# Hand-synchronised attention plus RWKV-style FFN kernel: ordering the reuse of the score-tile ring between evacuation and 32×32 transposes on the Vector engine

A Trainium2 kernel in raw Bass, reviewed for correctness before it was run.

## The reference

~~~python
import numpy as np
import jax
import jax.numpy as jnp
def _softmax(x, axis=-1):
    return jax.nn.softmax(x, axis=axis)
def _gelu(x):
    return jax.nn.gelu(x, approximate=True)
def _silu(x):
    return jax.nn.silu(x)
def _sigmoid(x):
    return jax.nn.sigmoid(x)
def _layernorm(x, axis=-1, eps=1e-05):
    m = jnp.mean(x, axis=axis, keepdims=True)
    v = jnp.var(x, axis=axis, keepdims=True)
    return (x - m) / jnp.sqrt(v + eps)
def _scatter_add(tgt, idx, src, axis=0):
    return tgt.at[idx].add(src)
def _segment_sum(src, seg, n):
    return jax.ops.segment_sum(src, seg, n)
kernel_name = 'mk_seq_postln_d1_jaxref_r8_a45d28'
def setup_inputs(seed: int=0):
    np.random.seed(seed)
    _w = jnp.asarray
    def _L0_attn_setup():
        import jax, jax.numpy as jnp
        import numpy as np
        HEADS = 16
        DIM_HEAD = 64
        EPS = 1e-08
        key = jax.random.key(seed)
        ks = jax.random.split(key, 5)
        B, N, D = (2, 256, 128)
        inner = HEADS * DIM_HEAD
        return {'x': jax.random.normal(ks[0], (B, N, D), jnp.float32), 'Wq': jax.random.normal(ks[1], (D, inner), jnp.float32) * D ** (-0.5), 'Wkv': jax.random.normal(ks[2], (D, 2 * inner), jnp.float32) * D ** (-0.5), 'Wo': jax.random.normal(ks[3], (inner, D), jnp.float32) * inner ** (-0.5), 'bo': jax.random.normal(ks[4], (D,), jnp.float32) * 0.02}
    _L0_attn_in = _L0_attn_setup()
    def _L0_ffn_setup():
        import jax, jax.numpy as jnp
        import numpy as np
        DIM = 128
        def _reference_tuple_inner(x, W_r, W_k, W_v, mu_r, mu_k):
            B, T, C = x.shape
            x_prev = jnp.concatenate([jnp.zeros((B, 1, C), x.dtype), x[:, :-1, :]], axis=1)
            xr = mu_r * x + (1.0 - mu_r) * x_prev
            xk = mu_k * x + (1.0 - mu_k) * x_prev
            r = jax.nn.sigmoid(jnp.einsum('btc,dc->btd', xr, W_r))
            k = jnp.einsum('btc,dc->btd', xk, W_k)
            k_act = jnp.square(jax.nn.relu(k))
            out = r * jnp.einsum('btc,dc->btd', k_act, W_v)
            new_state = x[:, -1, :]
            return (out, new_state)
        key = jax.random.key(seed)
        ks = jax.random.split(key, 6)
        B, T, C = (8, 256, DIM)
        x = jax.random.normal(ks[0], (B, T, C), dtype=jnp.float32)
        s = 1.0 / np.sqrt(C)
        W_r = jax.random.uniform(ks[1], (C, C), jnp.float32, -s, s)
        W_k = jax.random.uniform(ks[2], (C, C), jnp.float32, -s, s)
        W_v = jax.random.uniform(ks[3], (C, C), jnp.float32, -s, s)
        mu_r = jax.random.uniform(ks[4], (C,), jnp.float32)
        mu_k = jax.random.uniform(ks[5], (C,), jnp.float32)
        return {'x': x, 'W_r': W_r, 'W_k': W_k, 'W_v': W_v, 'mu_r': mu_r, 'mu_k': mu_k}
    _L0_ffn_in = _L0_ffn_setup()
    _d = {'L0_attn_x': _L0_attn_in['x'], 'L0_attn_Wq': _L0_attn_in['Wq'], 'L0_attn_Wkv': _L0_attn_in['Wkv'], 'L0_attn_Wo': _L0_attn_in['Wo'], 'L0_attn_bo': _L0_attn_in['bo'], 'L0_ffn_W_r': _L0_ffn_in['W_r'], 'L0_ffn_W_k': _L0_ffn_in['W_k'], 'L0_ffn_W_v': _L0_ffn_in['W_v'], 'L0_ffn_mu_r': _L0_ffn_in['mu_r'], 'L0_ffn_mu_k': _L0_ffn_in['mu_k']}
    _x0 = _d['L0_attn_x']
    _d['L0_attn_x'] = jax.random.normal(jax.random.fold_in(jax.random.key(seed), 1), (4, 1024, 128), dtype=_x0.dtype)
    del _x0
    return _d
def reference(L0_attn_x, L0_attn_Wq, L0_attn_Wkv, L0_attn_Wo, L0_attn_bo, L0_ffn_W_r, L0_ffn_W_k, L0_ffn_W_v, L0_ffn_mu_r, L0_ffn_mu_k):
    def _L0_attn_ref(x, Wq, Wkv, Wo, bo):
        import jax, jax.numpy as jnp
        import numpy as np
        HEADS = 16
        DIM_HEAD = 64
        EPS = 1e-08
        B, N, D = x.shape
        H, Dh = (HEADS, DIM_HEAD)
        scale = Dh ** (-0.5)
        q = (x @ Wq).reshape(B, N, H, Dh).transpose(0, 2, 1, 3)
        kv = x @ Wkv
        k = kv[..., :H * Dh].reshape(B, N, H, Dh).transpose(0, 2, 1, 3)
        v = kv[..., H * Dh:].reshape(B, N, H, Dh).transpose(0, 2, 1, 3)
        s = jnp.einsum('bhid,bhjd->bhij', q * scale, k)
        gm = jax.lax.stop_gradient(jnp.max(s, axis=-1, keepdims=True))
        causal_mask = jnp.triu(jnp.ones((N, N), bool), 1)
        p = jnp.where(causal_mask, 0.0, jnp.exp(s - gm))
        num = jnp.einsum('bhij,bhjd->bhid', p, v)
        out = num / (jnp.sum(p, axis=-1, keepdims=True) + EPS)
        out = out.transpose(0, 2, 1, 3).reshape(B, N, H * Dh)
        return out @ Wo + bo
    def _L0_ffn_ref(x, W_r, W_k, W_v, mu_r, mu_k):
        import jax, jax.numpy as jnp
        import numpy as np
        DIM = 128
        def _reference_tuple_inner(x, W_r, W_k, W_v, mu_r, mu_k):
            B, T, C = x.shape
            x_prev = jnp.concatenate([jnp.zeros((B, 1, C), x.dtype), x[:, :-1, :]], axis=1)
            xr = mu_r * x + (1.0 - mu_r) * x_prev
            xk = mu_k * x + (1.0 - mu_k) * x_prev
            r = jax.nn.sigmoid(jnp.einsum('btc,dc->btd', xr, W_r))
            k = jnp.einsum('btc,dc->btd', xk, W_k)
            k_act = jnp.square(jax.nn.relu(k))
            out = r * jnp.einsum('btc,dc->btd', k_act, W_v)
            new_state = x[:, -1, :]
            return (out, new_state)
        return _reference_tuple_inner(x, W_r, W_k, W_v, mu_r, mu_k)[0]
    x = L0_attn_x
    x = _layernorm(x + _L0_attn_ref(x, L0_attn_Wq, L0_attn_Wkv, L0_attn_Wo, L0_attn_bo), axis=-1)
    x = _layernorm(x + _L0_ffn_ref(x, L0_ffn_W_r, L0_ffn_W_k, L0_ffn_W_v, L0_ffn_mu_r, L0_ffn_mu_k), axis=-1)
    return x
_drawn_inputs = setup_inputs
def setup_inputs(seed=0):
    import zlib
    import numpy as np
    out = dict(_drawn_inputs(seed))
    spreads = {}
    factors = {'L0_attn_bo': 2.765, 'L0_ffn_W_r': 3.168, 'L0_ffn_mu_r': 6.253}
    for name, (base, spread) in spreads.items():
        noise = np.random.default_rng([zlib.crc32(name.encode()), seed]).standard_normal(out[name].shape)
        drawn = base * np.exp(spread * noise) if base else spread * noise
        out[name] = jnp.asarray(drawn.astype(out[name].dtype))
    for name, factor in factors.items():
        out[name] = (out[name] * factor).astype(out[name].dtype)
    return out
~~~

## The kernel before

This version failed with a data race:

~~~text
RaceCondition: Single-core race (core 0)
WRITE(tile) without proper synchronization with prior op READ(tile) which is DVE instruction #14, but this WRITE is only synchronized with DVE instructions through #12.
Prior Instruction I-6753 : DVE StreamTranspose wait:S[s_exp]>=1 out=[dt.float32@stage0_set:[[3072, 128], [64, 4], [1, 32]]] in=[dt.float32@tile_set:[[4096, 128], [1, 128]]]  update:S[s_turned]++1
Current Instruction I-6757 : DVE TensorScalarPtr wait:S[s_scores]>=5 out=[dt.float32@tile_set:[[4096, 128], [1, 1024]], dt.float32@neg_max_set:[[4, 128], [1, 1]]] in=[dt.float32@ps_s1_set:[[1024, 128], [1, 1024]], -0.125] op0=AluOpType.mult reverse0=False op1=AluOpType.min reverse1=False apply_transpose=False is_tensor_scalar_addr=False is_scalar_tensor_tensor=False is_tensor_tensor_scan=False negate_second_output=False  update:S[s_evac]++1
~~~

~~~python
from contextlib import ExitStack
import concourse.bass as bass
from concourse import mybir
F32 = mybir.dt.float32
F32R = mybir.dt.float32r
ALU = mybir.AluOpType
ACT = mybir.ActivationFunctionType
P = 128
B, N, C = 4, 1024, 128
HEADS, DH = 16, 64
TILES = N // P
PAIRS = HEADS // 2
ALL_PAIRS = B * PAIRS
SLOTS = 2 * TILES
HALF = N // 2
SCALE = DH ** -0.5
EPS_SUM = 1e-8
EPS_LN = 1e-5
RING = 4
XSLOTS = 2
MASKED = 3.0e38
UNITS = TILES // 2
UNIT_COLS = [(2 * u + 2) * 32 for u in range(UNITS)]
UNIT_AT = [16 * sum(UNIT_COLS[:u]) for u in range(UNITS)]
STAGE_COLS = [16 * UNIT_COLS[2], 16 * UNIT_COLS[3]]
MOVED = 16 * 16
QK = [("q", 0), ("q", 1), ("k", 0), ("k", 1)]
QK0 = [("q", 0), ("k", 0), ("k", 1), ("q", 1)]
QK_AT = {1: (0, 1), 3: (2,), 6: (3,)}
SPLIT_AT = {1: 0, 2: 1, 4: 2, 6: 3}
V_AT = {1: 0, 3: 1}
X_AT = 1
OUT_AT = {6: 0, 7: 1}
NORM_AT = {3: 0, 5: 1}
PV_AT = {0: ((0, 0, (0, 1)), (0, 1, (0, 1, 2, 3))), 2: ((1, 2, (0, 1, 2, 3, 4, 5)),),
         4: ((2, 3, (0, 1, 2, 3)),), 5: ((2, 3, (4, 5, 6, 7)),)}
PV_DONE = {0: 1, 1: 1, 2: 2, 3: 3}
SUMS_AT = 1
MIX_AT = 4
def x_half(p):
    b, r = p // PAIRS + 1, p % PAIRS
    return [(b, r - 1)] if b < B and r in (1, 2) else []
def slot_of(p, t, a):
    return 2 * ((TILES * p + t) % (RING // 2)) + a
def scores_at(p, t, a):
    return (SLOTS * p + 2 * t + a) % NSCORES
NSCORES = 3
NSHARED = 2
TURNS = []
for _p in range(ALL_PAIRS + 1):
    for _t in range(TILES):
        if _p > 0:
            for _k in sorted({_sum for _sum, _u, _js in PV_AT.get(_t, ()) if 0 in _js}):
                TURNS.append(("pv", _p - 1, _k))
        _qk = [("qk", _p + 1, n) for n in QK_AT.get(_t, ()) if _p + 1 < ALL_PAIRS]
        TURNS += _qk[0:1]
        if _t in V_AT and _p < ALL_PAIRS:
            TURNS.append(("v", _p // 2, 2 * (_p % 2) + V_AT[_t]))
        TURNS += _qk[1:]
        if _t == X_AT and _p < ALL_PAIRS:
            TURNS += [("x", b, c) for b, c in x_half(_p)]
        if _t in OUT_AT and _p > 0:
            TURNS.append(("out", _p - 1, OUT_AT[_t]))
BANK = {_turn: n % NSHARED for n, _turn in enumerate(TURNS)}
BANK_BEFORE = {_turn: TURNS[n - NSHARED] for n, _turn in enumerate(TURNS) if n >= NSHARED}
def norms_before(b, half):
    return max(2 * b - 1, 0) if half == 0 else min(2 * b + 2, 2 * B - 1)
def at_least(eng, sem, value):
    if value <= 0:
        return
    eng.wait_ge(sem, value)
def build(nc, x, wq, wkv, wo, bo, w_r, w_k, w_v, mu_r, mu_k, out):
    r_dram = nc.dram_tensor("recips", [2, 2, N], F32).ap()
    with ExitStack() as ctx:
        def sb(name, shape, dt=F32):
            return ctx.enter_context(nc.sbuf_tensor(name, shape, dt))
        def psum(name, shape):
            return ctx.enter_context(nc.psum_tensor(name, shape, F32))
        def sem(name):
            return ctx.enter_context(nc.semaphore(name))
        ident = sb("ident", [P, P])
        xs = sb("xs", [P, XSLOTS, 2, N], F32R)
        ws = sb("ws", [P, 3, 2, N], F32R)
        wos = sb("wos", [P, PAIRS, C])
        qs = sb("qs", [P, 2, 2, N], F32R)
        ks = sb("ks", [P, 2, 2, N], F32R)
        vs = sb("vs", [P, 2, TILES, 2, P])
        tile = sb("tile", [P, RING, N])
        neg_max = sb("neg_max", [P, RING])
        sums = sb("sums", [P, 2, 2, TILES])
        sums_eps = sb("sums_eps", [P, 2, 2, TILES])
        recips = sb("recips_sb", [P, 2, 2, TILES])
        stage = [sb(f"stage{n}", [P, cols]) for n, cols in enumerate(STAGE_COLS)]
        pt = sb("pt", [P, 16 * sum(UNIT_COLS)])
        ot = sb("ot", [P, N])
        rb = sb("rb", [P, N])
        y = sb("y", [P, B * N])
        x1t = sb("x1t", [P, 1 + N])
        full = [x1t[:, 1:1 + HALF], x1t[:, 1 + HALF:1 + N]]
        bo_col = sb("bo_col", [P, 1])
        small = sb("small", [P, 4])
        eps_col = sb("eps_col", [P, 1])
        ffn_t = sb("ffn_t", [P, 3, C])
        stats = sb("stats", [P, TILES, 6])
        mv = [sb(f"mv{n}", [P, TILES, 2]) for n in range(2)]
        dev = [sb(f"dev{n}", [P, TILES]) for n in range(2)]
        rstd = [sb(f"rstd{n}", [P, TILES]) for n in range(2)]
        ps_s = [psum(f"ps_s{n}", [P, N]) for n in range(NSCORES)]
        ps_x = [psum(f"ps_x{n}", [P, HALF]) for n in range(NSHARED)]
        bank4 = [ps_x[0][:, :], ps_x[1][:, :], ps_s[2][:, 0:HALF], ps_s[2][:, HALF:N]]
        def stage_unit(u):
            return stage[u % 2][:, 0:16 * UNIT_COLS[u]].rearrange("p (x b c) -> p x b c", x=4, b=4)
        def pt_unit(u):
            return pt[:, UNIT_AT[u]:UNIT_AT[u] + 16 * UNIT_COLS[u]].rearrange("p (x a c) -> p x a c", x=4, a=4)
        idle = pt[:, UNIT_AT[3]:UNIT_AT[3] + 4 * N]
        x_raw = [idle[:, 0:N]] + [y[:, b * N:(b + 1) * N] for b in range(1, B)]
        w_raw = [idle[:, (1 + n) * N:(2 + n) * N] for n in range(3)]
        w_ffn = pt[:, UNIT_AT[2]:UNIT_AT[2] + 3 * C].rearrange("p (w c) -> p w c", w=3)
        s_ident = sem("s_ident")
        s_x0raw = [sem(f"s_x0raw{c}") for c in range(2)]
        s_xraw = [sem(f"s_xraw{b}") for b in range(B)]
        s_w0raw = [sem(f"s_w0raw{w}") for w in range(3)]
        s_wraw = sem("s_wraw")
        s_bo = sem("s_bo")
        s_small = sem("s_small")
        s_wo = sem("s_wo")
        s_xturned = sem("s_xturned")
        s_xhi = sem("s_xhi")
        s_xlo = sem("s_xlo")
        s_xy = sem("s_xy")
        s_w0hi = sem("s_w0hi")
        s_w0lo = sem("s_w0lo")
        s_whi = sem("s_whi")
        s_wlo = sem("s_wlo")
        s_proj0 = sem("s_proj0")
        s_hi0 = sem("s_hi0")
        s_lo0 = sem("s_lo0")
        s_proj = sem("s_proj")
        s_full = sem("s_full")
        s_qkhi = sem("s_qkhi")
        s_qklo = sem("s_qklo")
        s_vproj = sem("s_vproj")
        s_vs = sem("s_vs")
        s_scores = sem("s_scores")
        s_evac = sem("s_evac")
        s_masked = sem("s_masked")
        s_exp = sem("s_exp")
        s_turned = sem("s_turned")
        s_moved = [sem(f"s_moved{u}") for u in range(UNITS)]
        s_pv = sem("s_pv")
        s_ot = sem("s_ot")
        s_eps = sem("s_eps")
        s_recip = sem("s_recip")
        s_rdram = sem("s_rdram")
        s_rb = sem("s_rb")
        s_norm = sem("s_norm")
        s_out = sem("s_out")
        s_outc = sem("s_outc")
        s_yadd = sem("s_yadd")
        f_mu = sem("f_mu")
        f_yt = sem("f_yt")
        f_stats = sem("f_stats")
        f_mv = sem("f_mv")
        f_dev = sem("f_dev")
        f_rstd = sem("f_rstd")
        f_x1 = sem("f_x1")
        f_x1t = sem("f_x1t")
        f_x1c = sem("f_x1c")
        f_prev = sem("f_prev")
        f_mix = sem("f_mix")
        f_k = sem("f_k")
        f_relu = sem("f_relu")
        f_act = sem("f_act")
        f_r = sem("f_r")
        f_sig = sem("f_sig")
        f_v = sem("f_v")
        f_gate = sem("f_gate")
        f_sum = sem("f_sum")
        f_fin = sem("f_fin")
        f_w = sem("f_w")
        f_wt = sem("f_wt")
        f_wc = sem("f_wc")
        f_stored = sem("f_stored")
        def tokens(cols):
            return cols.rearrange("p (t c) -> p t c", t=TILES)
        x1 = [tokens(tile[:, n, :]) for n in (0, 1)]
        gate = [tokens(tile[:, n, :]) for n in (2, 3)]
        mix_r = [pt[:, n:n + N] for n in (0, UNIT_AT[2])]
        mix_k = [pt[:, n + N:n + 2 * N] for n in (0, UNIT_AT[2])]
        relu = [pt[:, UNIT_AT[3] + n * N:UNIT_AT[3] + (n + 1) * N] for n in (0, 1)]
        fin = [tokens(y[:, b * N:(b + 1) * N]) for b in range(B)]
        block = ctx.enter_context(nc.Block())
        @block.sync
        def _(sp):
            def load_tokens(b, done):
                sp.dma_start(x_raw[b].rearrange("p (t c) -> p t c", t=TILES),
                             x[b, :, :].rearrange("(t p) c -> p t c", p=P)).then_inc(done, 16)
            for c in range(2):
                sp.dma_start(x_raw[0][:, c * HALF:(c + 1) * HALF].rearrange("p (t c) -> p t c", t=4),
                             x[0, c * HALF:(c + 1) * HALF, :].rearrange("(t p) c -> p t c", p=P)
                             ).then_inc(s_x0raw[c], 16)
            sp.dma_start(w_raw[0][:, 2 * P:N], wq[:, 2 * P:N]).then_inc(s_wraw, 16)
            sp.dma_start(w_raw[1][:, 2 * P:N], wkv[:, 2 * P:N]).then_inc(s_wraw, 16)
            sp.dma_start(w_raw[2][:, 2 * P:N], wkv[:, N + 2 * P:2 * N]).then_inc(s_wraw, 16)
            for n, w in enumerate((w_r, w_k, w_v)):
                sp.dma_start(w_ffn[:, n, :], w).then_inc(f_w, 16)
            for b in range(1, B):
                load_tokens(b, s_xraw[b])
            sp.dma_start(wos[:, :, :], wo.rearrange("(a p) c -> p a c", p=P)).then_inc(s_wo, 16)
            sp.dma_start(small[:, 0:1], mu_r.rearrange("(p a) -> p a", a=1)).then_inc(s_small, 16)
            sp.dma_start(small[:, 1:2], mu_k.rearrange("(p a) -> p a", a=1)).then_inc(s_small, 16)
            def move(p, u):
                if p == 0 and u == 2:
                    sp.wait_ge(f_wt, 1)
                if p == 0 and u == 3:
                    sp.wait_ge(s_wlo, 3)
                    sp.wait_ge(s_w0lo, 3)
                at_least(sp, s_pv, 3 * (p - 1) + PV_DONE[u])
                sp.wait_ge(s_turned, SLOTS * p + 4 * u + 4)
                for a in range(4):
                    for b in range(4):
                        sp.dma_start(pt_unit(u)[32 * b:32 * b + 32, :, a, :], stage_unit(u)[32 * a:32 * a + 32, :, b, :]
                                     ).then_inc(s_moved[u], 16)
            def spread_recips(p):
                sp.wait_ge(s_recip, p + 1)
                at_least(sp, s_rb, 32 * (p - 1))
                sp.dma_start(r_dram[p % 2, :, :].rearrange("a (p t) -> p a t", p=P),
                             recips[:, p % 2, :, :]).then_inc(s_rdram, 16)
                sp.wait_ge(s_rdram, 16 * (p + 1))
                at_least(sp, s_norm, 2 * p)
                for a in range(2):
                    sp.dma_start(rb[a * DH:(a + 1) * DH, :], r_dram[p % 2, a, :].partition_broadcast(DH)
                                 ).then_inc(s_rb, 16)
            for p in range(ALL_PAIRS + 1):
                if p > 0:
                    spread_recips(p - 1)
                    move(p - 1, 3)
                if p < ALL_PAIRS:
                    for u in range(3):
                        move(p, u)
            for b in range(B):
                sp.wait_ge(f_fin, b + 1)
                sp.dma_start(out[b, :, :].rearrange("(t p) c -> p t c", p=P), fin[b]).then_inc(f_stored, 16)
            sp.wait_ge(f_stored, 16 * B)
        @block.gpsimd
        def _(pool):
            pool.memset(ident[:, :], 0.0).then_inc(s_ident, 1)
            pool.memset(eps_col[:, :], EPS_LN).then_inc(s_ident, 1)
            pool.memset(x1t[:, 0:1], 0.0).then_inc(s_ident, 1)
            pool.wait_ge(s_ident, 3)
            pool.affine_select(out=ident[:, :], in_=ident[:, :], compare_op=ALU.not_equal, fill=1.0,
                               base=0, pattern=[[-1, P]], channel_multiplier=1).then_inc(s_ident, 1)
            fill = pool.to_reg(MASKED)
            pool.wait_ge(s_wraw, 48)
            for w in range(3):
                pool.tensor_copy(ws[:, w, 0, 2 * P:N], w_raw[w][:, 2 * P:N]).then_inc(s_whi, 1)
                pool.wait_ge(s_whi, w + 1)
                pool.tensor_tensor(ws[:, w, 1, 2 * P:N], w_raw[w][:, 2 * P:N], ws[:, w, 0, 2 * P:N].bitcast(F32),
                                   ALU.subtract).then_inc(s_wlo, 1)
            def split(p, n):
                what, c = QK[n]
                dst = qs if what == "q" else ks
                hi, lo = (dst[:, p % 2, h, c * HALF:(c + 1) * HALF] for h in (0, 1))
                done = 4 * (p - 1) + n
                at_least(pool, s_scores, SLOTS * (p - 1))
                pool.wait_ge(s_full, done + 1)
                pool.tensor_copy(hi, full[n % 2]).then_inc(s_qkhi, 1)
                pool.wait_ge(s_qkhi, done + 1)
                pool.tensor_tensor(lo, full[n % 2], hi.bitcast(F32), ALU.subtract).then_inc(s_qklo, 1)
            def mask(p, t, a):
                slot = 2 * t + a
                block_of = tile[:, slot_of(p, t, a), t * P:(t + 1) * P]
                pool.wait_ge(s_evac, SLOTS * p + slot + 1)
                pool.affine_select(out=block_of, in_=block_of, compare_op=ALU.is_ge, fill=fill, base=0,
                                   pattern=[[-1, P]], channel_multiplier=1).then_inc(s_masked, 1)
            def norm(p, c):
                cols = ot[:, c * HALF:(c + 1) * HALF].rearrange("p (t i) -> p t i", t=4)
                pool.wait_ge(s_ot, 2 * p + c + 1)
                pool.wait_ge(s_rb, 32 * (p + 1))
                pool.tensor_tensor(cols, cols, rb[:, :].rearrange("p (i t) -> p t i", t=TILES)[:, 4 * c:4 * c + 4, :],
                                   ALU.mult).then_inc(s_norm, 1)
            def add_out(p, c):
                b = p // PAIRS
                cols = y[:, b * N + c * HALF:b * N + (c + 1) * HALF]
                pool.wait_ge(s_outc, 2 * p + c + 1)
                pool.tensor_tensor(cols, cols, ot[:, c * HALF:(c + 1) * HALF], ALU.add).then_inc(s_yadd, 1)
            for p in range(ALL_PAIRS + 2):
                for t in range(TILES):
                    if p < ALL_PAIRS:
                        mask(p, t, 0)
                        mask(p, t, 1)
                    if t == 0 and p > 1:
                        add_out(p - 2, 1)
                    if t in NORM_AT and 0 < p <= ALL_PAIRS:
                        norm(p - 1, NORM_AT[t])
                    if t in SPLIT_AT and p + 1 < ALL_PAIRS:
                        split(p + 1, SPLIT_AT[t])
                    if t == 7 and 0 < p <= ALL_PAIRS:
                        add_out(p - 1, 0)
        @block.scalar
        def _(act):
            act.dma_start(w_raw[0][:, 0:2 * P], wq[:, 0:2 * P]).then_inc(s_w0raw[0], 16)
            act.dma_start(w_raw[1][:, 0:2 * P], wkv[:, 0:2 * P]).then_inc(s_w0raw[1], 16)
            act.dma_start(w_raw[2][:, 0:2 * P], wkv[:, N:N + 2 * P]).then_inc(s_w0raw[2], 16)
            act.dma_start(bo_col[:, :], bo.rearrange("(p a) -> p a", a=1)).then_inc(s_bo, 16)
            def high_of_weights(w):
                act.wait_ge(s_w0raw[w], 16)
                act.activation(ws[:, w, 0, 0:2 * P], w_raw[w][:, 0:2 * P], ACT.Copy).then_inc(s_w0hi, 1)
            high_of_weights(0)
            high_of_weights(1)
            for c in range(2):
                act.wait_ge(s_xturned, c + 1)
                act.activation(xs[:, 0, 0, c * HALF:(c + 1) * HALF], ps_s[c][:, 0:HALF], ACT.Copy).then_inc(s_xhi, 1)
            high_of_weights(2)
            for n, (what, c) in enumerate(QK0):
                dst = qs if what == "q" else ks
                act.wait_ge(s_proj0, n + 1)
                act.activation(dst[:, 0, 0, c * HALF:(c + 1) * HALF], bank4[n % 3], ACT.Copy
                               ).then_inc(s_hi0, 1)
                if n == 1:
                    act.wait_ge(s_bo, 16)
                    act.wait_ge(s_xlo, 2)
                    for h in range(2):
                        act.activation(y[:, h * HALF:(h + 1) * HALF], ps_s[h][:, 0:HALF], ACT.Identity,
                                       bias=bo_col[:, 0:1]).then_inc(s_xy, 1)
            act.wait_ge(f_wt, 1)
            act.activation(ffn_t[:, :, :], bank4[3][:, 0:3 * C].rearrange("p (w c) -> p w c", w=3), ACT.Copy
                           ).then_inc(f_wc, 1)
            def take_x(b, c):
                turned = ps_x[BANK["x", b, c]]
                act.wait_ge(s_xturned, 2 * b + c + 1)
                act.activation(xs[:, b % XSLOTS, 0, c * HALF:(c + 1) * HALF], turned[:, :], ACT.Copy
                               ).then_inc(s_xhi, 1)
                act.activation(y[:, b * N + c * HALF:b * N + (c + 1) * HALF], turned[:, :], ACT.Identity,
                               bias=bo_col[:, 0:1]).then_inc(s_xy, 1)
            def deviations(b, half):
                act.wait_ge(f_mv, TILES * norms_before(b, half) + TILES)
                act.activation(dev[half][:, :], mv[half][:, :, 1], ACT.Sqrt, bias=eps_col[:, 0:1]).then_inc(f_dev, 1)
            def tokens_before(b):
                act.wait_ge(f_x1t, b + 1)
                at_least(act, f_mix, 2 * b)
                act.activation(x1t[:, 1:N + 1], ps_s[1][:, :], ACT.Copy).then_inc(f_x1c, 1)
                act.wait_ge(f_x1c, b + 1)
                at_least(act, f_r, 2 * (b - 1))
                for n, mix in enumerate((mix_r, mix_k)):
                    act.activation(mix[b % 2], x1t[:, 0:N], ACT.Copy, scale=small[:, 2 + n:3 + n]
                                   ).then_inc(f_prev, 1)
            def exp_of(p, t, a):
                slot = 2 * t + a
                if t == 0 and a == 0:
                    at_least(act, s_eps, p - 1)
                act.wait_ge(s_masked, SLOTS * p + slot + 1)
                at = slot_of(p, t, a)
                cols = tile[:, at, 0:(t + 1) * P]
                act.activation(cols, cols, ACT.Exp, bias=neg_max[:, at:at + 1], scale=-1.0,
                               accum_out=sums[:, p % 2, a, t:t + 1]).then_inc(s_exp, 1)
            def take_qk(p, n):
                done = 4 * (p - 1) + n
                act.wait_ge(s_proj, done + 1)
                at_least(act, s_qklo, done - 1)
                act.activation(full[n % 2], ps_x[BANK["qk", p, n]][:, :], ACT.Copy).then_inc(s_full, 1)
            def take_v(i, n):
                act.wait_ge(s_vproj, 4 * i + n + 1)
                at_least(act, s_pv, 6 * (i - 1))
                act.activation(vs[:, i % 2, 2 * n:2 * n + 2, :, :],
                               ps_x[BANK["v", i, n]][:, :].rearrange("p (t e c) -> p t e c", t=2, e=2), ACT.Copy
                               ).then_inc(s_vs, 1)
            def take_values(p, k):
                c = min(k, 1)
                lo, hi = ((0, HALF), (HALF, HALF + 2 * P), (HALF + 2 * P, N))[k]
                act.wait_ge(s_pv, 3 * p + k + 1)
                at_least(act, s_yadd, 2 * (p - 1) + c + 1)
                act.activation(ot[:, lo:hi], ps_x[BANK["pv", p, k]][:, lo - c * HALF:hi - c * HALF], ACT.Copy
                               ).then_inc(s_ot, 1)
            def take_out(p, c):
                act.wait_ge(s_out, 2 * p + c + 1)
                act.activation(ot[:, c * HALF:(c + 1) * HALF], ps_x[BANK["out", p, c]][:, :], ACT.Copy
                               ).then_inc(s_outc, 1)
            for p in range(ALL_PAIRS + 1):
                for t in range(TILES):
                    if t == 0 and p > 1:
                        take_out(p - 2, 1)
                    if t == 7 and p > 0:
                        take_out(p - 1, 0)
                    if p + 1 < ALL_PAIRS and t in QK_AT:
                        take_qk(p + 1, QK_AT[t][0])
                    if t in V_AT and p < ALL_PAIRS:
                        take_v(p // 2, 2 * (p % 2) + V_AT[t])
                    if p + 1 < ALL_PAIRS:
                        for n in QK_AT.get(t, ())[1:]:
                            take_qk(p + 1, n)
                    if t == X_AT and p < ALL_PAIRS:
                        for b, c in x_half(p):
                            take_x(b, c)
                    if p < ALL_PAIRS:
                        exp_of(p, t, 0)
                    if t == 5 and p > 0:
                        take_values(p - 1, 2)
                    if p < ALL_PAIRS:
                        exp_of(p, t, 1)
                    if t == 0 and p > 0:
                        take_values(p - 1, 0)
                    if t == 2 and p > 0:
                        take_values(p - 1, 1)
                    if p == ALL_PAIRS and t == SUMS_AT:
                        deviations(0, 0)
                    if p == ALL_PAIRS and t == MIX_AT:
                        act.wait_ge(s_qklo, 4 * (ALL_PAIRS - 1))
                        act.wait_ge(f_mu, 1)
                        tokens_before(0)
            take_out(ALL_PAIRS - 1, 1)
            for b in range(1, B + 1):
                if b < B:
                    deviations(b, 0)
                for c in range(2):
                    act.wait_ge(f_k, 2 * (b - 1) + c + 1)
                    act.activation(relu[(b - 1) % 2][:, c * HALF:(c + 1) * HALF], bank4[c], ACT.Relu
                                   ).then_inc(f_relu, 1)
                for c, bank in enumerate(bank4[2:4]):
                    act.wait_ge(f_r, 2 * (b - 1) + c + 1)
                    act.activation(gate[(b - 1) % 2][:, 4 * c:4 * c + 4, :],
                                   bank.rearrange("p (t c) -> p t c", t=4), ACT.Sigmoid).then_inc(f_sig, 1)
                if b < B:
                    tokens_before(b)
                deviations(b - 1, 1)
        @block.vector
        def _(dve):
            def low_of_weights(w):
                dve.wait_ge(s_w0hi, w + 1)
                dve.tensor_tensor(ws[:, w, 1, 0:2 * P], w_raw[w][:, 0:2 * P], ws[:, w, 0, 0:2 * P].bitcast(F32),
                                  ALU.subtract).then_inc(s_w0lo, 1)
            low_of_weights(0)
            low_of_weights(1)
            for c in range(2):
                cols = slice(c * HALF, (c + 1) * HALF)
                dve.wait_ge(s_xhi, c + 1)
                dve.tensor_tensor(xs[:, 0, 1, cols], ps_s[c][:, 0:HALF], xs[:, 0, 0, cols].bitcast(F32), ALU.subtract
                                  ).then_inc(s_xlo, 1)
            for n, (what, c) in enumerate(QK0):
                dst = qs if what == "q" else ks
                hi, lo = (dst[:, 0, h, c * HALF:(c + 1) * HALF] for h in (0, 1))
                dve.wait_ge(s_hi0, n + 1)
                dve.tensor_tensor(lo, bank4[n % 3], hi.bitcast(F32), ALU.subtract).then_inc(s_lo0, 1)
            low_of_weights(2)
            def low_of_tokens(b, c):
                cols = slice(c * HALF, (c + 1) * HALF)
                dve.wait_ge(s_xy, 2 * b + c + 1)
                dve.tensor_tensor(xs[:, b % XSLOTS, 1, cols], ps_x[BANK["x", b, c]][:, :],
                                  xs[:, b % XSLOTS, 0, cols].bitcast(F32), ALU.subtract).then_inc(s_xlo, 1)
            def evacuate(p, t, a):
                dve.wait_ge(s_scores, SLOTS * p + 2 * t + a + 1)
                at = slot_of(p, t, a)
                dve.tensor_scalar(tile[:, at, :], ps_s[scores_at(p, t, a)][:, :], -SCALE, None, ALU.mult, ALU.min,
                                  accum_out=neg_max[:, at:at + 1]).then_inc(s_evac, 1)
            def turn_tile(p, t, a):
                u = t // 2
                if t % 2 == 0 and a == 0:
                    at_least(dve, s_moved[(u + 2) % UNITS], MOVED * (p + u // 2))
                dve.wait_ge(s_exp, SLOTS * p + 2 * t + a + 1)
                dve.transpose(stage_unit(u)[:, 2 * a + t % 2, :, 0:32 * (t + 1)],
                              tile[:, slot_of(p, t, a), 0:(t + 1) * P].rearrange("p (j b k) -> p b j k", b=4, k=32)
                              ).then_inc(s_turned, 1)
            def recips_of(p):
                dve.wait_ge(s_exp, SLOTS * (p + 1))
                dve.tensor_scalar(sums_eps[:, p % 2, :, :], sums[:, p % 2, :, :], EPS_SUM, None, ALU.add
                                  ).then_inc(s_eps, 1)
                at_least(dve, s_rdram, 16 * (p - 1))
                dve.wait_ge(s_eps, p + 1)
                dve.reciprocal(recips[:, p % 2, :, :], sums_eps[:, p % 2, :, :]).then_inc(s_recip, 1)
            def moments(b, half, src):
                done = TILES * norms_before(b, half)
                for t in range(TILES):
                    dve.bn_stats(stats[:, t, :], src[:, t, :]).then_inc(f_stats, 1)
                for t in range(TILES):
                    dve.wait_ge(f_stats, done + t + 1)
                    dve.bn_aggr(mv[half][:, t, :], stats[:, t, :]).then_inc(f_mv, 1)
            def normed(b, half, dst, src, done):
                n = norms_before(b, half) + 1
                dve.wait_ge(f_dev, n)
                dve.reciprocal(rstd[half][:, :], dev[half][:, :]).then_inc(f_rstd, 1)
                dve.wait_ge(f_rstd, n)
                for t in range(TILES):
                    ins = dve.tensor_scalar(dst[:, t, :], src[:, t, :], mv[half][:, t, 0:1], rstd[half][:, t:t + 1],
                                            ALU.subtract, ALU.mult)
                ins.then_inc(done, 1)
            def first_moments(b):
                dve.wait_ge(f_yt, b + 1)
                moments(b, 0, tokens(ps_s[0][:, :]))
            def mixes(b):
                for n, mix in enumerate((mix_r, mix_k)):
                    dve.wait_ge(f_prev, 2 * b + n + 1)
                    dve.scalar_tensor_tensor(out=mix[b % 2], in0=x1t[:, 1:N + 1], scalar=small[:, n:n + 1],
                                             in1=mix[b % 2], op0=ALU.mult, op1=ALU.add).then_inc(f_mix, 1)
            for p in range(ALL_PAIRS + 1):
                for t in range(TILES):
                    if p < ALL_PAIRS:
                        evacuate(p, t, 0)
                        evacuate(p, t, 1)
                    if t == 0 and p > 0:
                        recips_of(p - 1)
                    if t == X_AT and p < ALL_PAIRS:
                        for b, c in x_half(p):
                            low_of_tokens(b, c)
                    q, u = (p, t - 1) if t > 0 else (p - 1, TILES - 1)
                    if 0 <= q < ALL_PAIRS:
                        turn_tile(q, u, 0)
                        turn_tile(q, u, 1)
                    if p == ALL_PAIRS and t == SUMS_AT:
                        first_moments(0)
                        normed(0, 0, x1[0], tokens(ps_s[0][:, :]), f_x1)
                    if p == ALL_PAIRS and t == MIX_AT:
                        dve.wait_ge(s_small, 32)
                        dve.tensor_scalar(small[:, 2:4], small[:, 0:2], -1.0, 1.0, ALU.mult, ALU.add
                                          ).then_inc(f_mu, 1)
                        mixes(0)
            for b in range(1, B + 1):
                q = (b - 1) % 2
                if b < B:
                    first_moments(b)
                for c in range(2):
                    dve.wait_ge(f_relu, 2 * (b - 1) + c + 1)
                    cols = relu[q][:, c * HALF:(c + 1) * HALF]
                    dve.scalar_tensor_tensor(out=cols, in0=bank4[c], scalar=0.0, in1=cols,
                                             op0=ALU.max, op1=ALU.mult).then_inc(f_act, 1)
                if b < B:
                    normed(b, 0, x1[b % 2], tokens(ps_s[0][:, :]), f_x1)
                for c in range(2):
                    dve.wait_ge(f_sig, 2 * (b - 1) + c + 1)
                    dve.wait_ge(f_v, 2 * (b - 1) + c + 1)
                    part = gate[q][:, 4 * c:4 * c + 4, :]
                    dve.tensor_tensor(part, part, bank4[c].rearrange("p (t c) -> p t c", t=4), ALU.mult
                                      ).then_inc(f_gate, 1)
                dve.wait_ge(f_gate, 2 * b)
                dve.tensor_tensor(gate[q], gate[q], x1[q], ALU.add).then_inc(f_sum, 1)
                dve.wait_ge(f_sum, b)
                moments(b - 1, 1, gate[q])
                if b < B:
                    mixes(b)
                normed(b - 1, 1, fin[b - 1], gate[q], f_fin)
        @block.tensor
        def _(pe):
            mm = nc.tensor.matmul
            turn = nc.tensor.transpose
            terms = ((0, 0), (1, 0), (0, 1))
            pe.wait_ge(s_ident, 4)
            def project_qk(p, what, c, bank, done):
                b, r = divmod(p, PAIRS)
                for m, (wh, xh) in enumerate(terms):
                    ins = mm(bank, ws[:, "qk".index(what), wh, r * P:(r + 1) * P],
                             xs[:, b % XSLOTS, xh, c * HALF:(c + 1) * HALF], start=(m == 0), stop=(m == 2))
                ins.then_inc(done, 1)
            def project_v(i, n, bank):
                b, r = divmod(2 * i, PAIRS)
                for t in range(2):
                    at = slice((2 * n + t) * P, (2 * n + t + 1) * P)
                    for m, (wh, xh) in enumerate(terms):
                        ins = mm(bank[:, 2 * t * P:2 * (t + 1) * P], xs[:, b % XSLOTS, xh, at],
                                 ws[:, 2, wh, r * P:(r + 2) * P], start=(m == 0), stop=(m == 2))
                ins.then_inc(s_vproj, 1)
            def turn_x(b, c, bank):
                for t in range(4):
                    ins = turn(bank[:, t * P:(t + 1) * P], x_raw[b][:, (4 * c + t) * P:(4 * c + t + 1) * P], ident[:, :])
                ins.then_inc(s_xturned, 1)
            for c in range(2):
                pe.wait_ge(s_x0raw[c], 16)
                turn_x(0, c, ps_s[c])
            pe.wait_ge(s_w0lo, 2)
            for n, (what, c) in enumerate(QK0):
                pe.wait_ge(s_xlo, c + 1)
                if n >= 3:
                    pe.wait_ge(s_lo0, n - 2)
                project_qk(0, what, c, bank4[n % 3], s_proj0)
            pe.wait_ge(f_w, 48)
            for n in range(3):
                ins = turn(bank4[3][:, n * C:(n + 1) * C], w_ffn[:, n, :], ident[:, :])
            ins.then_inc(f_wt, 1)
            pe.wait_ge(s_lo0, 4)
            pe.wait_ge(f_wc, 1)
            def drained(unit):
                if unit not in BANK_BEFORE:
                    return
                kind, p, n = BANK_BEFORE[unit]
                if kind == "qk":
                    pe.wait_ge(s_full, 4 * (p - 1) + n + 1)
                elif kind == "v":
                    pe.wait_ge(s_vs, 4 * p + n + 1)
                elif kind == "pv":
                    pe.wait_ge(s_ot, 3 * p + n + 1)
                elif kind == "x":
                    pe.wait_ge(s_xy, 2 * p + n + 1)
                    pe.wait_ge(s_xlo, 2 * p + n + 1)
                else:
                    pe.wait_ge(s_outc, 2 * p + n + 1)
            def scores(p, t):
                if t == 0 and p > 0:
                    pe.wait_ge(s_qklo, 4 * p)
                if p == 0 and t == 0:
                    pe.wait_ge(s_xy, 2)
                at_least(pe, s_evac, SLOTS * p + 2 * t + 2 - NSCORES)
                for c in range(2):
                    for m, (kh, qh) in enumerate(terms):
                        for a in range(2):
                            rows = slice(a * DH, (a + 1) * DH)
                            ins = mm(ps_s[scores_at(p, t, a)][:, c * HALF:(c + 1) * HALF], qs[rows, p % 2, qh, t * P:(t + 1) * P],
                                     ks[rows, p % 2, kh, c * HALF:(c + 1) * HALF], start=(m == 0), stop=(m == 2))
                            if c == 1 and m == 2:
                                ins.then_inc(s_scores, 1)
            def qk_of(p, n):
                b, r = divmod(p, PAIRS)
                unit = ("qk", p, n)
                if p == 2 and n == 0:
                    pe.wait_ge(s_wlo, 3)
                if r == 0 and n == 0:
                    pe.wait_ge(s_xlo, 2 * b + 2)
                drained(unit)
                project_qk(p, *QK[n], ps_x[BANK[unit]][:, :], s_proj)
            def v_of(p, n):
                unit = ("v", p // 2, 2 * (p % 2) + n)
                if p == 0 and n == 0:
                    pe.wait_ge(s_w0lo, 3)
                drained(unit)
                project_v(p // 2, 2 * (p % 2) + n, ps_x[BANK[unit]])
            def values(p, k, u, js):
                bank = ps_x[BANK["pv", p, k]]
                cols = (u % 2) * 2 * P
                final = 2 * u + 1
                if js[0] == 0:
                    pe.wait_ge(s_moved[u], MOVED * (p + 1))
                if js[0] == 0 and u != 1:
                    drained(("pv", p, k))
                pe.wait_ge(s_vs, 4 * (p // 2) + js[-1] // 2 + 1)
                for j in js:
                    second = j == final
                    for a in range(2):
                        moving = pt_unit(u)[:, 2 * a + second:2 * a + 2, :, 32 * j:32 * j + 32]
                        ins = mm(bank[a * DH:(a + 1) * DH, cols + second * P:cols + 2 * P],
                                 vs[:, p // 2 % 2, j, p % 2, a * DH:(a + 1) * DH], moving,
                                 start=(j == 0), stop=(j == final))
                if js[-1] == final and u > 0:
                    ins.then_inc(s_pv, 1)
            def project_out(p, c):
                unit = ("out", p, c)
                pe.wait_ge(s_norm, 2 * p + c + 1)
                if p == 0 and c == 0:
                    pe.wait_ge(s_wo, 16)
                drained(unit)
                mm(ps_x[BANK[unit]][:, :], wos[:, p % PAIRS, :], ot[:, c * HALF:(c + 1) * HALF], start=True, stop=True
                   ).then_inc(s_out, 1)
            def turn_sums(b):
                pe.wait_ge(s_yadd, 2 * PAIRS * (b + 1))
                at_least(pe, f_x1, b)
                for t in range(TILES):
                    ins = turn(ps_s[0][:, t * P:(t + 1) * P], y[:, b * N + t * P:b * N + (t + 1) * P], ident[:, :])
                ins.then_inc(f_yt, 1)
            def turn_normed(b):
                pe.wait_ge(f_x1, b + 1)
                at_least(pe, f_x1c, b)
                for t in range(TILES):
                    ins = turn(ps_s[1][:, t * P:(t + 1) * P], x1[b % 2][:, t, :], ident[:, :])
                ins.then_inc(f_x1t, 1)
            for p in range(ALL_PAIRS + 1):
                for t in range(TILES):
                    if p < ALL_PAIRS:
                        scores(p, t)
                    if p > 0:
                        for k, u, js in PV_AT.get(t, ()):
                            values(p - 1, k, u, js)
                    if p + 1 < ALL_PAIRS and t in QK_AT:
                        qk_of(p + 1, QK_AT[t][0])
                    if t in V_AT and p < ALL_PAIRS:
                        v_of(p, V_AT[t])
                    if p + 1 < ALL_PAIRS:
                        for n in QK_AT.get(t, ())[1:]:
                            qk_of(p + 1, n)
                    if t == X_AT and p < ALL_PAIRS:
                        for b, c in x_half(p):
                            unit = ("x", b, c)
                            drained(unit)
                            pe.wait_ge(s_xraw[b], 16)
                            turn_x(b, c, ps_x[BANK[unit]])
                    if t in OUT_AT and p > 0:
                        project_out(p - 1, OUT_AT[t])
                    if p == ALL_PAIRS and t == SUMS_AT:
                        pe.wait_ge(s_evac, SLOTS * ALL_PAIRS)
                        turn_sums(0)
                    if p == ALL_PAIRS and t == MIX_AT:
                        turn_normed(0)
            for b in range(1, B + 1):
                q = (b - 1) % 2
                if b < B:
                    turn_sums(b)
                if b == 1:
                    pe.wait_ge(s_outc, 2 * ALL_PAIRS)
                    pe.wait_ge(s_ot, 3 * ALL_PAIRS)
                pe.wait_ge(f_mix, 2 * b)
                at_least(pe, f_gate, 2 * (b - 1))
                for c in range(2):
                    mm(bank4[c], ffn_t[:, 1, :], mix_k[q][:, c * HALF:(c + 1) * HALF], start=True, stop=True
                       ).then_inc(f_k, 1)
                at_least(pe, f_sig, 2 * (b - 1))
                for c, bank in enumerate(bank4[2:4]):
                    for t in range(4):
                        ins = mm(bank[:, t * P:(t + 1) * P], mix_r[q][:, (4 * c + t) * P:(4 * c + t + 1) * P],
                                 ffn_t[:, 0, :], start=True, stop=True)
                    ins.then_inc(f_r, 1)
                for c in range(2):
                    pe.wait_ge(f_act, 2 * (b - 1) + c + 1)
                    for t in range(4):
                        ins = mm(bank4[c][:, t * P:(t + 1) * P], relu[q][:, (4 * c + t) * P:(4 * c + t + 1) * P],
                                 ffn_t[:, 2, :], start=True, stop=True)
                    ins.then_inc(f_v, 1)
                if b < B:
                    turn_normed(b)
_INS = ["L0_attn_x", "L0_attn_Wq", "L0_attn_Wkv", "L0_attn_Wo", "L0_attn_bo",
        "L0_ffn_W_r", "L0_ffn_W_k", "L0_ffn_W_v", "L0_ffn_mu_r", "L0_ffn_mu_k"]
def kernel(**inputs):
    import numpy as np
    import concourse.bacc as bacc
    from concourse.bass_utils import run_bass_kernel_spmd
    nc = bacc.Bacc("TRN2", target_bir_lowering=False, num_devices=1)
    arrays, args = {}, []
    for name in _INS:
        a = np.ascontiguousarray(inputs[name])
        arrays[f"in_{name}"] = a
        args.append(nc.dram_tensor(f"in_{name}", a.shape, mybir.dt.from_np(a.dtype), kind="ExternalInput").ap())
    out = nc.dram_tensor("out", (B, N, C), F32, kind="ExternalOutput").ap()
    build(nc, *args, out)
    return run_bass_kernel_spmd(nc, [arrays], core_ids=[0]).results[0]["out"]
~~~

## The change

The kernel streams 32 head pairs through score matmuls, a scaled evacuation with a running min, a causal mask, an exp, a DVE block transpose and quadrant-swapping DMAs that form P-transposed for the value matmuls. The score tiles live in a ring of four slots, so each evacuation overwrites the tile of two steps earlier. The change makes `evacuate` wait until the transpose of that earlier tile has signalled `s_turned`, because issue order on the Vector engine does not count as ordering.

~~~diff
--- before.py
+++ after.py
@@ -447,8 +447,9 @@
                 dve.wait_ge(s_xy, 2 * b + c + 1)
                 dve.tensor_tensor(xs[:, b % XSLOTS, 1, cols], ps_x[BANK["x", b, c]][:, :],
                                   xs[:, b % XSLOTS, 0, cols].bitcast(F32), ALU.subtract).then_inc(s_xlo, 1)
             def evacuate(p, t, a):
+                at_least(dve, s_turned, SLOTS * p + 2 * (t - 2) + a + 1)
                 dve.wait_ge(s_scores, SLOTS * p + 2 * t + a + 1)
                 at = slot_of(p, t, a)
                 dve.tensor_scalar(tile[:, at, :], ps_s[scores_at(p, t, a)][:, :], -SCALE, None, ALU.mult, ALU.min,
                                   accum_out=neg_max[:, at:at + 1]).then_inc(s_evac, 1)
~~~

## The check

The check is the build for the chip, then a run in the instruction-level simulator with its race detector on. The run must end, and the outputs must be finite and agree with the reference within bounds. The ways it can end:

A. it passes
B. a data race: two accesses to the same memory (SBUF, PSUM or DRAM) that nothing orders, a PSUM bank conflict among them
C. a semaphore race: a wait that different increments can meet, or an increment or clear that is not ordered with a wait and can change what the wait sees
D. deadlock or hang: instructions wait on each other for ever, whether the build finds the cycle, the simulator stops, or the run times out
E. NaN or inf turns up in an output or on the way
F. wrong values: finite, but they differ from the reference by more than the check allows
G. a read of memory that was never written or still holds another tile's data, or an access out of bounds
H. the build refuses the kernel: no space, an operand or instruction that the hardware rules do not allow, or a check of the builder such as low-precision accumulation
I. the chip stops the program with an error

## The review, before the run

**The new wait.** `at_least(dve, s_turned, SLOTS * p + 2 * (t - 2) + a + 1)` guards `tile[:, at, :]`.
- `slot_of` repeats every two steps, so the earlier user of the slot is (p, t-2, a). Its transpose is increment number 16p+2(t-2)+a+1, so the value is exact.
- At p=0, t=2, a=0 the wait is for 1, which is the reported pair.
- At p=1, t=0 it is 13, the turn of (0,6,0). At p=1, t=1 it is 15, the turn of (0,7,0).
- At p=0, t<2 the value is at most 0 and is skipped.
- Each awaited turn is issued earlier on DVE, so the wait cannot block itself.
- `neg_max` reuse is covered, since the turn waited on `s_exp`.
- The Trainium skill's Vector engine page agrees that same-engine program order is not enough for a read-after-write; it does not speak of a write-after-read such as this one.

**Checked and found safe.**
- Score banks: `SLOTS * p + 2 * t + 2 - NSCORES` means item n-2 has been evacuated before its bank is rewritten.
- Stage reuse: `s_moved[(u + 2) % UNITS]` at `MOVED * (p + u // 2)` names the other unit on the same stage buffer. Sixteen DMAs of 16 give 256 per unit and pair.
- `pt` reuse: `3 * (p - 1) + PV_DONE[u]` matches three `s_pv` increments per pair.
- Shared PSUM banks: `TURNS` matches the PE issue order. `drained` uses 4 per pair for qk, 4 per i for v, 3 per pair for pv and 2 for out.
- `full`, `qs`/`ks`, `vs` and `xs`: the waits on `s_qklo`, `s_scores`, `s_pv` and `s_xturned` hold.
- Transpose layout: pt[32b+k, x, a, 32j+i] holds query 32a+i and key 128j+32b+k, which `values` reads correctly.
- PSUM start flags: u=0 closes before u=1 clears the bank, and u=3 uses its own turn of a bank.
- Deadlock: no cycle found through SP `spread_recips`, `move(p-1,3)`, `move(p,0..2)` and the turns.
- Build: the diff adds only waits to a kernel that already built.

**Doubtful: unwritten stage columns.** For even t, the last 32 columns of each x row are not written on first use, yet `move` copies them. `values` never reads them, because j=final uses only x=2a+1. NaN is carried but not consumed.

**Least trusted: `ot` between ACT and Pool.** `take_values(p, k)` runs for k=0,1,2 and each call ends in `.then_inc(s_ot, 1)`, so `s_ot` rises by three per pair. `drained` (`3 * p + n + 1`) and the tail (`3 * ALL_PAIRS`) agree. But `norm` has `pool.wait_ge(s_ot, 2 * p + c + 1)`, which counts two per pair.

For p=0, c=1 the wait is for 2, met by k=0 and k=1. `norm(0,1)` reads and writes `ot[:, 512:1024]`, while `take_values(0,2)`, the third increment, writes `ot[:, 768:1024]`. The need is 3.

Nothing else orders the two accesses:
- Pool reaches `norm(0,1)` at loop 1, t=5, after `mask(1,5,1)`, which waits for `evac(1,5,1)`. That evacuation knows PE only through `scores(1,5)` and ACT only through `exp(1,3,1)`.
- ACT runs `take_values(0,2)` after `exp_of(1,5,0)`. It needs `s_pv >= 3`, from `values(0,2,3,(4,5,6,7))`, which PE issues after `scores(1,5)`.
- `s_rb` follows `recips_of(0)` at loop 1, t=0, and says nothing about the values.

If ACT goes first, Pool's access is unsynchronised with that write. If Pool goes first, it reads unwritten columns and ACT's later write conflicts with it. Later pairs are worse: p=1, c=0 waits for 3, already reached by pair 0. The new `s_turned` wait lets the run get past the first report, and this one should come next. The wait should be 3p+1 for c=0 and 3p+3 for c=1.

A report of a read of unwritten memory could come first if Pool wins and the simulator stops on the multiply.

A 2%, B 84%, C 1%, D 3%, E 5%, F 2%, G 2%, H 0.5%, I 0.5%

Forecast: B.

## The result

The version read memory that it had not written, or went out of bounds.

~~~text
RuntimeError: Attempt to read data for sbuf tensor stage0 (id: 18) accessed memory that's partially uninitialized
~~~

## The repair

A later version passed the same check. Against the failing version:

~~~diff
--- before.py
+++ after.py
@@ -146,6 +146,7 @@
         s_masked = sem("s_masked")
         s_exp = sem("s_exp")
         s_turned = sem("s_turned")
+        s_gaps = sem("s_gaps")
         s_moved = [sem(f"s_moved{u}") for u in range(UNITS)]
         s_pv = sem("s_pv")
         s_ot = sem("s_ot")
@@ -210,6 +211,8 @@
             sp.dma_start(small[:, 0:1], mu_r.rearrange("(p a) -> p a", a=1)).then_inc(s_small, 16)
             sp.dma_start(small[:, 1:2], mu_k.rearrange("(p a) -> p a", a=1)).then_inc(s_small, 16)
             def move(p, u):
+                if p == 0 and u == 0:
+                    sp.wait_ge(s_gaps, 2)
                 if p == 0 and u == 2:
                     sp.wait_ge(f_wt, 1)
                 if p == 0 and u == 3:
@@ -251,6 +254,8 @@
             pool.affine_select(out=ident[:, :], in_=ident[:, :], compare_op=ALU.not_equal, fill=1.0,
                                base=0, pattern=[[-1, P]], channel_multiplier=1).then_inc(s_ident, 1)
             fill = pool.to_reg(MASKED)
+            for n in range(2):
+                pool.memset(stage[n][:, :], 0.0).then_inc(s_gaps, 1)
             pool.wait_ge(s_wraw, 48)
             for w in range(3):
                 pool.tensor_copy(ws[:, w, 0, 2 * P:N], w_raw[w][:, 2 * P:N]).then_inc(s_whi, 1)
@@ -275,7 +280,7 @@
                                    pattern=[[-1, P]], channel_multiplier=1).then_inc(s_masked, 1)
             def norm(p, c):
                 cols = ot[:, c * HALF:(c + 1) * HALF].rearrange("p (t i) -> p t i", t=4)
-                pool.wait_ge(s_ot, 2 * p + c + 1)
+                pool.wait_ge(s_ot, 3 * p + 2 * c + 1)
                 pool.wait_ge(s_rb, 32 * (p + 1))
                 pool.tensor_tensor(cols, cols, rb[:, :].rearrange("p (i t) -> p t i", t=TILES)[:, 4 * c:4 * c + 4, :],
                                    ALU.mult).then_inc(s_norm, 1)
@@ -457,6 +462,8 @@
                 u = t // 2
                 if t % 2 == 0 and a == 0:
                     at_least(dve, s_moved[(u + 2) % UNITS], MOVED * (p + u // 2))
+                if p == 0 and t == 0 and a == 0:
+                    dve.wait_ge(s_gaps, 2)
                 dve.wait_ge(s_exp, SLOTS * p + 2 * t + a + 1)
                 dve.transpose(stage_unit(u)[:, 2 * a + t % 2, :, 0:32 * (t + 1)],
                               tile[:, slot_of(p, t, a), 0:(t + 1) * P].rearrange("p (j b k) -> p b j k", b=4, k=32)
~~~

## Which parts matter

Each of these was run through the same check:

- only the part of the repair at lines 149 to 149 (from `s_moved = [sem(f"s_moved{u}") for u in range(UNITS)]`) of the failing version: read memory that it had not written, or went out of bounds, as before
- only the part of the repair at lines 278 to 278 (from `pool.wait_ge(s_ot, 2 * p + c + 1)`) of the failing version: read memory that it had not written, or went out of bounds, as before
- the repair without its part at lines 213 to 213 (from `if p == 0 and u == 2:`) of the failing version: passed the check
- the repair without its part at lines 254 to 254 (from `pool.wait_ge(s_wraw, 48)`) of the failing version: deadlocked ("DeadlockException: Deadlock detected! / simulate(): machine quiescent with 56 timeline(s) still parked — deadlock: /   core 0 I-10043: parked on DeviceAcquire { device: Engine { engine: PE, component: WAIT_STAGE }, role: OTHER, parts: DeviceParts { mask: 65535, mode: 0 } }")
- the repair without its part at lines 278 to 278 (from `pool.wait_ge(s_ot, 2 * p + c + 1)`) of the failing version: failed with a data race ("RaceCondition: Single-core race (core 0) / READ(ot) without proper synchronization with prior op WRITE(ot) which is Activation instruction #59, but this READ is only synchronized with Activation instructions through #55. / Prior Instruction I-4702 : ACT Activation wait:S[s_pv]>=3 out=[dt.float32@ot_set+768:[[1024, 128], [1, 256]]] in=[dt.float32@ps_x0_set+256:[[512, 128], [1, 256]], 0, 1, 0] func=ActivationFunctionType.Copy  update:S[s_ot]++1")
- the repair without its part at lines 460 to 460 (from `dve.wait_ge(s_exp, SLOTS * p + 2 * t + a + 1)`) of the failing version: passed the check

## Why

**The fault.** A transpose writes fewer columns of `stage` than the move reads. `turn_tile` writes `stage_unit(u)[:, 2 * a + t % 2, :, 0:32 * (t + 1)]`. `move` reads `stage_unit(u)[32 * a:32 * a + 32, :, b, :]`, that is, every `x` and every column of the unit.

Unit 0 has `UNIT_COLS[0]` = 64 columns and four `x` rows.
- t=0 (`x` = 0 for a=0, 2 for a=1) writes columns 0 to 31 of 64.
- t=1 (`x` = 1 and 3) writes all 64.

Each of the sixteen DMAs of `move(0, 0)` therefore reads 4 × 64 = 256 elements per partition. Of these, 64 had never been written: columns 32 to 63 of `x` = 0 and of `x` = 2. This is the refused read of `stage0`. `move` is the only code that reads `stage`, and `move(0, 0)` is the first move that SP issues. The message does not say which of the sixteen DMAs was caught, but all have the same gap.

**Why it shows only now.** `move(0, 0)` waits for `s_turned` to reach 4, and the fourth turn is (0, 1, 1). DVE issues it in trip t=2, after `evacuate(0, 2, 0)` and `evacuate(0, 2, 1)`. The earlier version was stopped by the race at `s_scores>=5`, which is `evacuate(0, 2, 0)`. The added `s_turned` wait removes that race, and the run then reaches the move.

**What the repair does.** `pool.memset(stage[n][:, :], 0.0)` writes both buffers whole. That covers the gaps of unit 0 and also those of the other units: t=2 writes 96 of 128 columns, t=4 writes 160 of 192, and t=6 writes 224 of 256. `s_gaps` only orders the memsets.
- Without the memsets the run deadlocked. DVE's first turn and SP's first move then wait for `s_gaps` at 2, and no instruction raises it.
- Without the wait in `move` the run passed, because DVE's wait on `s_gaps` precedes every turn and SP waits for the turns.
- Without DVE's wait the run passed too. The first turn needs `s_exp`, which needs `s_masked`, and Pool issues its masks after the memsets.
- Either wait could therefore be dropped alone in these runs. Dropping both was not run.
- The declaration of `s_gaps` alone changed nothing.

**Cure or silence.** The gap columns are dead data. In `values`, j = `final` is the only j that addresses the last 32 columns, and it takes `2 * a + second:2 * a + 2`, which is `x` = 2a+1 alone. The zeros satisfy the check and change no result. Moving only the written columns would avoid the read itself (not run).

**A second fault.** `pool.wait_ge(s_ot, 2 * p + c + 1)` counts two increments per pair where `take_values` makes three. It has nothing to do with this message: repairing it alone left the failure as before. The repair without it failed with a race on `ot`, against an ACT write of 256 columns at 768 that waits `s_pv>=3`. That write is `take_values(0, 2)`. The new value, `3 * p + 2 * c + 1`, gives 3p+1 and 3p+3, which is a true cure.

**Not settled.** No run held the memsets without both waits. The first failure does not say how often the `ot` race would have struck.

## On a chip

By the code, the unwritten columns would do no harm on a chip: the DMA would carry whatever bits `stage` held into `pt` columns that `values` does not read, and the FFN code writes its parts of `pt` again before its matmuls read them, so only the checker objects. The `ot` race, which is separate, could do harm, since the Trainium skill's architecture page calls unsynchronised concurrent access to the same memory a real hazard.

## The review in hindsight

The review found the place and then let it go: "For even t, the last 32 columns of each x row are not written on first use, yet `move` copies them. `values` never reads them ... NaN is carried but not consumed." The first two statements are right. The assumption left unchecked was that only the final consumer counts. The move is itself a read, and its `:, b, :` beside `0:32 * (t + 1)` showed 32 unwritten columns of 64 at `move(0, 0)`. The review gave G 2%.

The order was also wrong. It said of the `ot` race that "this one should come next", but that race lies in loop 1 at t=5, while `move(0, 0)` runs during pair 0, as soon as four turns are done.

The `ot` finding itself was correct. The run without the repair of that wait failed on the very write it named, and the repair uses its 3p+1 and 3p+3. It was the second fault in time, so B was the wrong letter for the first failure.

## What to carry to other kernels

When a DMA or copy moves a whole buffer whose producers write it in ragged pieces, compare the columns written with the columns read on the first trip: the copy is a read that the checker refuses, even if nothing uses the gap later. When a repair removes the first stop, ask which suspect the run reaches next in time, starting with the first pair or trip, and not which looks gravest. Where several calls raise one semaphore, count the increments per pair against every wait on it, as with three `s_ot` increments against waits that counted two.
